# A change to a kernel

A Trainium2 kernel in raw Bass. Each change is traced through the code before it is run; then its result is given, and at the end why.

## The inputs

From the reference program:

~~~python
kernel_name = 'mk_cond_seq_d2_seqx_r2_47a4c6'
~~~

The reference program's inputs, by name, type and shape:

~~~text
x: float32 [8, 512, 512]
cond_2048: float32 [8, 1024]
mask_BxS_ik0: int32 [8, 512]
L0_cond_norm_scale: float32 [512]
L0_cond_norm_bias: float32 [512]
L0_cond_Wq: float32 [512, 512]
L0_cond_bq: float32 [512]
L0_cond_Wk: float32 [512, 512]
L0_cond_bk: float32 [512]
L0_cond_Wv: float32 [512, 512]
L0_cond_bv: float32 [512]
L0_cond_film_emb_W: float32 [1024, 1024]
L0_cond_film_emb_b: float32 [1024]
L0_cond_film_norm_scale: float32 [512]
L0_cond_film_norm_bias: float32 [512]
L0_cond_film_out_W: float32 [512, 512]
L0_cond_film_out_b: float32 [512]
L1_cond_ln1_g: float32 [512]
L1_cond_ln1_b: float32 [512]
L1_cond_Wqkv: float32 [512, 1536]
L1_cond_bqkv: float32 [1536]
L1_cond_Wproj: float32 [512, 512]
L1_cond_bproj: float32 [512]
L1_cond_W_ada: float32 [1024, 1536]
L1_cond_b_ada: float32 [1536]
L1_cond_W_in: float32 [512, 2048]
L1_cond_W_conv: float32 [1024, 1, 4]
L1_cond_b_conv: float32 [1024]
L1_cond_W_x: float32 [1024, 96]
L1_cond_W_dt: float32 [64, 1024]
L1_cond_b_dt: float32 [1024]
L1_cond_A_log: float32 [1024, 16]
L1_cond_D_param: float32 [1024]
L1_cond_W_out: float32 [1024, 512]
L1_cond_ln2_g: float32 [1024]
L1_cond_ln2_b: float32 [1024]
L1_cond_W_full: float32 [1024, 512]
L1_cond_b_full: float32 [512]
~~~

## The kernel

This version passes the check below. Parts that the changes do not touch are left out, as marked.

~~~python
from contextlib import ExitStack
import numpy as np
import concourse.bass as bass
from concourse import mybir
ALU = mybir.AluOpType
ACT = mybir.ActivationFunctionType
F32 = mybir.dt.float32
I32 = mybir.dt.int32
AX = mybir.AxisListType.X
P = 128
B, T, D, E = 8, 512, 512, 1024
TT, DC, EC = T // P, D // P, E // P
H0, DH0 = 16, 32
H1, DH1 = 8, 64
DI, N, RANK, TAPS = 1024, 16, 64, 4
IC = DI // P
XD = RANK + 2 * N
EPS = 1e-5
EXP_AND_LN = "natural_log_exp_and_others"
LN_NEAR_1 = "natural_log"
MASKED = -float(2 ** 100)
VECTORS = [
# ... lines 23 to 28 left out
COL, NCOL = {}, 0
# ... lines 30 to 33 left out
NCUR = VALID + TT
class Link:
    def __init__(self, eng, sem, per):
        self.eng, self.sem, self.per = eng, sem, per
    def begin(self, b, n=0):
        self.base, self.n = b * self.per, n
    def __call__(self, ins):
        ins.then_inc(self.sem, 1)
        self.n += 1
        self.eng.wait_ge(self.sem, self.base + self.n)
    def end(self):
        assert self.n == self.per, (self.n, self.per)
class Ring:
    def __init__(self, banks, full, emptied, order):
        self.banks, self.full, self.emptied = banks, full, emptied
        self.place = {key: i for i, (key, _) in enumerate(order)}
        counts = dict.fromkeys(emptied, 0)
        self.left = []
        for _, who in order:
            counts[who] += 1
            self.left.append((emptied[who], counts[who]))
    def bank(self, *key):
        return self.banks[self.place[key] % len(self.banks)]
    def at(self, *key):
        return self.place[key] + 1
    def done(self, *key):
        return self.left[self.place[key]]
    def wait_free(self, pe, *key):
        i = self.place[key] - len(self.banks)
        if i >= 0:
            pe.wait_ge(*self.left[i])
def build(nc, a, out):
    ctx = ExitStack()
    with ctx:
        def sem(name, c=ctx):
            return c.enter_context(nc.semaphore(name))
        def sb(name, shape, dt=F32, c=ctx):
            return c.enter_context(nc.sbuf_tensor(name, shape, dt))
        x1_d = nc.dram_tensor("x1_d", (B, T, D), F32, kind="Internal").ap()
        xm_d = nc.dram_tensor("xm_d", (B, P, DC, T), F32, kind="Internal").ap()
        attn_d = nc.dram_tensor("attn_d", (B, T, D), F32, kind="Internal").ap()
        gate_d = nc.dram_tensor("gate_d", (B, D), F32, kind="Internal").ap()
        b_d = nc.dram_tensor("b_d", (B, N, T), F32, kind="Internal").ap()
        diag_d = nc.dram_tensor("diag_d", (2, P, IC // 2, TAPS, P), F32, kind="Internal").ap()
        space = ctx.enter_context(nc.psum_tensor("bank", [P, 8, 512], F32))
        bank = [space[:, i, :] for i in range(8)]
# ... lines 80 to 85 left out
        def col(name, c):
            return cols[:, COL[name] + c:COL[name] + c + 1]
# ... lines 88 to 100 left out
        def load(eng, name):
            return eng.dma_start(W[name], a[name].rearrange("(c p) n -> p c n", p=P))
        def load_wide(eng, name):
            src = {"xr": a["L1_cond_W_in"][:, 0:DI], "z": a["L1_cond_W_in"][:, DI:2 * DI],
                   "out": a["L1_cond_W_out"], "full": a["L1_cond_W_full"]}[name]
            eng.dma_start(wide[name], src.rearrange("(c p) n -> p c n", p=P)).then_inc(arrived[name], 16)
        with early:
            X = sb("X", [P, TT, D], c=early)
# ... lines 109 to 111 left out
def setup(nc, a, bank, ident, cols, bq8, aneg, convw, per_batch, gate_d, diag_d, X, load, arrived):
    ctx = ExitStack()
    with ctx:
        def sem(name):
            return ctx.enter_context(nc.semaphore(name))
        def sb(name, shape, dt=F32):
            return ctx.enter_context(nc.sbuf_tensor(name, shape, dt))
# ... lines 119 to 161 left out
            def _(pool):
                nc.gpsimd.memset(zeros[:], 0.0).then_inc(zeroed, 1)
                pool.wait_ge(zeroed, 1)
                nc.gpsimd.affine_select(out=ident[:], in_=zeros[:], compare_op=ALU.not_equal, fill=1.0, base=0,
                                        pattern=[[-1, P]], channel_multiplier=1).then_inc(ident_done, 1)
                pool.wait_ge(ident_done, 1)
                pool.wait_ge(par_in, 32)
                for c in range(IC):
                    for k in range(TAPS):
                        nc.gpsimd.tensor_tensor(diag[:, c, k, :], ident[:], convw[:, c, k:k + 1].to_broadcast([P, P]), ALU.mult).then_inc(diag_done, 1)
            @block.scalar
            def _(act):
                act.dma_start(aneg[:], a["L1_cond_A_log"].rearrange("(c p) n -> p c n", p=P)).then_inc(par_in, 16)
                act.dma_start(convw[:], a["L1_cond_W_conv"].rearrange("(c p) o k -> p c (o k)", p=P)).then_inc(par_in, 16)
                act.dma_start(wada[:], a["L1_cond_W_ada"].rearrange("(c p) n -> p c n", p=P)).then_inc(ada_in, 16)
                act.dma_start(ada_bias[:], a["L1_cond_b_ada"].rearrange("(o n) -> o n", o=1).to_broadcast([B, 3 * D])).then_inc(ada_in, 16)
                act.wait_ge(cond_in, 16)
                nc.scalar.activation(scond[:], cond[:], ACT.Silu).then_inc(silu_done, 1)
                act.wait_ge(par_in, 32)
                nc.scalar.activation(aneg[:], aneg[:], ACT.Exp).then_inc(a_exp, 1)
# ... lines 182 to 241 left out
def attend(nc, a, bank, ident, cols, col, bq8, per_batch, x1_d, xm_d, attn_d, X, W, load, load_wide, arrived):
    ctx = ExitStack()
    with ctx:
        def sem(name):
            return ctx.enter_context(nc.semaphore(name))
        def sb(name, shape, dt=F32):
            return ctx.enter_context(nc.sbuf_tensor(name, shape, dt))
        wqkv, wproj = W["L1_cond_Wqkv"], W["L1_cond_Wproj"]
        bias = {k: sb(f"bias_{k}", [P, D]) for k in ("q", "v", "film", "proj")}
        H = sb("H", [P, TT, D])
        NT = sb("NT", [P, DC, T])
        KT = sb("KT", [P, DC, T])
        Q = sb("Q", [P, TT, D])
        QT = KT
        V = sb("V", [P, TT, D])
        ATT = sb("ATT", [P, DC, P])
# ... lines 258 to 263 left out
        XM = sb("XM", [P, DC, T])
        Q2, K2 = sb("Q2", [P, DC, T]), sb("K2", [P, DC, T])
        V2 = sb("V2", [P, TT, D])
        PR = sb("PR", [P, 2, 2, TT, T])
        PT = sb("PT", [P, 2, 2, T])
        nsmax, rsum, rrec = (sb(k, [P, 2, TT, 2]) for k in ("nsmax", "rsum", "rrec"))
        OUT = PR[:, 0, 0]
# ... lines 271 to 289 left out
        PAIRS = H1 // 2
# ... lines 291 to 293 left out
        O_V, O_PV, O_P = 0, TT, TT + PAIRS
# ... lines 295 to 299 left out
        SLOTS = 1 + H1 * TT
        def l0_alone(l0, n):
            for g in range(SLOTS):
                l0(n, g)
# ... lines 304 to 306 left out
                def load_mask(n):
                    sp.wait_ge(mbias_done, n)
                    sp.dma_start(mask[:], a["mask_BxS_ik0"][bass.ds(n, 1), :].to_broadcast([P, T])).then_inc(mask_in, 16)
                def load_x(n):
                    stored, normed = n * 16, n * TT
                    sp.wait_ge(x1_out, stored)
                    sp.wait_ge(x1hat, normed)
                    sp.dma_start(X[:], a["x"][n].rearrange("(t p) d -> p t d", p=P)).then_inc(x_in, 16)
                def store_l0(n):
                    sp.wait_ge(m1_done, n * M1 + M1)
                    sp.dma_start(x1_d[n].rearrange("(t p) d -> p t d", p=P), X[:]).then_inc(x1_out, 16)
                    sp.wait_ge(t1_done, n * T1 + T1)
                    sp.dma_start(xm_d[n], XM[:]).then_inc(xm_out, 16)
                def store_l1(b):
                    sp.wait_ge(o_done, b * O + O)
                    sp.dma_start(attn_d[b].rearrange("(t p) d -> p t d", p=P), OUT).then_inc(attn_out, 16)
# ... lines 323 to 345 left out
                def l0(n):
                    pool.wait_ge(t1_done, n * T1)
                    nc.gpsimd.tensor_copy(cur[:], per_batch[:, n, :]).then_inc(cur_done, 1)
                    for t in range(TT):
                        pool.wait_ge(xhat, n * TT + t + 1)
                        nc.gpsimd.tensor_tensor(X[:, t, :], X[:, t, :], bias["film"][:], ALU.add).then_inc(xb_done, 1)
                def normalise(b, hp, t):
                    pool.wait_ge(rec_done, (b * PAIRS + hp) * TT + t + 1)
                    for e in range(2):
                        p = PR[:, hp % 2, e, t, :]
                        nc.gpsimd.tensor_tensor(p, p, rrec[:, hp % 2, t, e:e + 1].to_broadcast([P, T]), ALU.mult).then_inc(pnorm, 1)
# ... lines 357 to 369 left out
                def inv_std(n, i):
                    act.wait_ge(ln_var, n * 3 + i + 1)
                    nc.scalar.activation(rt[:], veps[:], ACT.Ln).then_inc(ln_ln, 1)
                    act.wait_ge(ln_ln, n * 3 + i + 1)
                    nc.scalar.activation(rs[:], rt[:], ACT.Exp, scale=-0.5).then_inc(ln_r0, 1)
# ... lines 375 to 429 left out
                    def probabilities(hp, t):
                        for e in range(2):
                            act.wait_ge(smax, b * SC + (hp * TT + t) * 2 + e + 1)
                            if hp >= 2 and t == 0:
                                act.wait_ge(pt_full, b * PTN + (hp - 1) * 2 * TT)
                            if hp == 0 and b:
                                act.wait_ge(attn_out, b * 16)
                            nc.scalar.activation(PR[:, hp % 2, e, t, :], sc_bank[e][:], ACT.Exp, bias=nsmax[:, hp % 2, t, e:e + 1],
                                                 accum_out=rsum[:, hp % 2, t, e:e + 1]).then_inc(pexp, 1)
                    def head_out(hp):
                        act.wait_ge(pv_done, (b * PAIRS + hp + 1) * TT)
                        nc.scalar.activation(Q2[:, hp, :], o_bank[:], ACT.Identity, bias=col("L1_cond_bqkv", 2 * DC + hp)).then_inc(o_done, 1)
# ... lines 442 to 465 left out
                def variance(src):
                    for t in range(TT):
                        last = nc.vector.bn_stats(stats[:, t, :], src[:, t, :])
                    link0(last)
                    nc.vector.memset(spare[:], 0.0)
                    for t in range(TT):
                        last = nc.vector.bn_aggr(mv[:, t, :], stats[:, t, :])
                    link0(last)
                    nc.vector.tensor_scalar(veps[:], mv[:, :, 1], EPS, None, ALU.add).then_inc(ln_var, 1)
                def norm(n, i, src, dst, ready):
                    dve.wait_ge(ln_r0, n * 3 + i + 1)
                    link0(nc.vector.tensor_tensor(rt[:], rs[:], rs[:], ALU.mult))
                    link0(nc.vector.scalar_tensor_tensor(out=rt[:], in0=rt[:], scalar=-0.5, in1=veps[:], op0=ALU.mult, op1=ALU.mult))
                    link0(nc.vector.scalar_tensor_tensor(out=rs[:], in0=rt[:], scalar=1.5, in1=rs[:], op0=ALU.add, op1=ALU.mult))
                    for t in range(TT):
                        nc.vector.tensor_scalar(dst[:, t, :], src[:, t, :], mv[:, t, 0:1], rs[:, t:t + 1],
                                                ALU.subtract, ALU.mult).then_inc(ready, 1)
                def l0_begin(n):
                    link0.begin(n)
                    dve.wait_ge(x_in, n * 16 + 16)
                    variance(X)
                    dve.wait_ge(t1_full, n * T1)
                    norm(n, 0, X, H, xhat)
# ... lines 489 to 558 left out
                    def score_max(hp, t):
                        for e in range(2):
                            dve.wait_ge(sc_full, b * SC + (hp * TT + t) * 2 + e + 1)
                            nc.vector.tensor_reduce(nsmax[:, hp % 2, t, e:e + 1], sc_bank[e][:], AX, ALU.max, negate=True).then_inc(smax, 1)
                    def invert(hp, t):
                        dve.wait_ge(pexp, b * SC + (hp * TT + t + 1) * 2)
                        nc.vector.reciprocal(rrec[:, hp % 2, t, :], rsum[:, hp % 2, t, :]).then_inc(rec_done, 1)
                    def turned(hp, k, e):
                        i = (hp * TT + k) * 2 + e
                        if hp * TT + k >= 2:
                            dve.wait_ge(pv_done, b * PAIRS * TT + hp * TT + k - 1)
                        dve.wait_ge(pt_full, b * PTN + i + 1)
                        nc.vector.tensor_copy(PT[:, k % 2, e, :], pt_bank[:]).then_inc(pt_done, 1)
# ... lines 572 to 588 left out
                            if n is not None:
                                l0(n, 2 + (hp * TT + k) * 2)
                    for t in range(TT):
                        dve.wait_ge(o_full, b * 2 * TT + TT + t + 1)
                        nc.vector.tensor_tensor(OUT[:, t, :], vp_bank[t % 2][:], bias["proj"][:], ALU.add).then_inc(o_done, 1)
                dve.wait_ge(bias_in, 4 * 16)
                dve.wait_ge(blocks_done, P // DH0)
                l0_begin(0)
                l0_alone(l0, 0)
                for b in range(B - 1):
                    l1(b, b + 1)
                l1(B - 1, None)
            @block.tensor
            def _(pe):
                def turn(dst, src, c):
                    for t in range(TT):
                        last = nc.tensor.transpose(dst[:, t * P:(t + 1) * P], src[:, t, c * P:(c + 1) * P], ident[:])
                    return last
                def product(dst, lhs, rhs):
                    for c in range(DC):
                        last = nc.tensor.matmul(dst[:], lhs(c), rhs(c), start=(c == 0), stop=(c == DC - 1))
                    return last
                def l0(n, g):
                    def m1_free(i):
                        pe.wait_ge(m1_done, n * M1 + max(i - 1, 0))
                    def turns(i):
                        pe.wait_ge(t1_done, n * T1 + i)
                    def t1_free(i):
                        pe.wait_ge(t1_done, n * T1 + max(i - 1, 0))
                    if S_TURN_X <= g < S_TURN_X + DC:
                        if g == S_TURN_X:
                            pe.wait_ge(xhat, n * TT + TT)
                        t1_free(T1_X + g - S_TURN_X)
                        turn(turn_bank[(g - S_TURN_X) % 2], H, g - S_TURN_X).then_inc(t1_full, 1)
                    if S_E <= g < S_E + TT:
                        t = g - S_E
                        if t == 0:
                            pe.wait_ge(knorm, n * DC + DC)
                        t1_free(T1_E + t)
                        for c in range(DC):
                            last = nc.tensor.transpose(turn_bank[t % 2][:, c * P:(c + 1) * P], KT[:, c, t * P:(t + 1) * P], ident[:])
                        last.then_inc(t1_full, 1)
                    if S_K <= g < S_K + DC:
                        c = g - S_K
                        if c == 0:
                            turns(T1_X + DC)
                        m1_free(M1_K + c)
                        product(m1_bank[c % 2], lambda k: W["L0_cond_Wk"][:, k, c * P:(c + 1) * P], lambda k: NT[:, k, :]).then_inc(m1_full, 1)
                    for s, i, w in ((S_Q, M1_Q, "L0_cond_Wq"), (S_V, M1_V, "L0_cond_Wv")):
                        if s <= g < s + TT:
                            t = g - s
                            m1_free(i + t)
                            product(m1_bank[t % 2], lambda k: NT[:, k, t * P:(t + 1) * P], lambda k: W[w][:, k, :]).then_inc(m1_full, 1)
                    if S_TURN_Q <= g < S_TURN_Q + DC // 2:
                        for c in range(2 * (g - S_TURN_Q), 2 * (g - S_TURN_Q) + 2):
                            if c == 0:
                                pe.wait_ge(qexp, n * TT + TT)
                            t1_free(T1_Q + c)
                            turn(turn_bank[c % 2], Q, c).then_inc(t1_full, 1)
                    if g == S_ATT:
                        turns(T1_Q + DC)
                        pe.wait_ge(m1_done, n * M1 + M1_ATT)
                        for c in range(DC):
                            f = slice(c * P, (c + 1) * P)
                            for s in range(TT):
                                last = nc.tensor.matmul(m1_bank[0][:, f], V[:, s, f], H[:, s, f], start=(s == 0), stop=(s == TT - 1))
                        last.then_inc(m1_full, 1)
                    if S_Y <= g < S_Y + TT // 2:
                        if g == S_Y:
                            pe.wait_ge(m1_done, n * M1 + M1_ATT + 1)
                        for t in range(2 * (g - S_Y), 2 * (g - S_Y) + 2):
                            m1_free(M1_Y + t)
                            for c in range(DC):
                                last = nc.tensor.matmul(m1_bank[(t + 1) % 2][:, c * P:(c + 1) * P], QT[:, c, t * P:(t + 1) * P],
                                                        ATT[:, c, :], start=True, stop=True)
                            last.then_inc(m1_full, 1)
                    if g == S_TURN_Y:
                        pe.wait_ge(yhat, n * TT + TT)
                        for c in range(DC):
                            t1_free(T1_Y + c)
                            turn(turn_bank[c % 2], H, c).then_inc(t1_full, 1)
                    if S_F <= g < S_F + TT:
                        t = g - S_F
                        if t == 0:
                            turns(T1_Y + DC)
                        m1_free(M1_F + t)
                        product(m1_bank[(t + 1) % 2], lambda k: NT[:, k, t * P:(t + 1) * P], lambda k: W["L0_cond_film_out_W"][:, k, :]).then_inc(m1_full, 1)
                    if S_TURN_X1 <= g < S_TURN_X1 + DC // 2:
                        if g == S_TURN_X1:
                            pe.wait_ge(x1hat, n * TT + TT)
                        for c in range(2 * (g - S_TURN_X1), 2 * (g - S_TURN_X1) + 2):
                            t1_free(T1_X1 + c)
                            turn(turn_bank[c % 2], H, c).then_inc(t1_full, 1)
                def l1(b, n):
                    pe.wait_ge(t1_done, (b + 1) * T1)
                    pe.wait_ge(o_done, b * O)
                    for i in range(2 * DC):
                        pe.wait_ge(t2_done, b * T2 + max(i - 1, 0))
                        product(qk_bank[i % 2], lambda k: wqkv[:, k, i * P:(i + 1) * P], lambda k: XM[:, k, :]).then_inc(t2_full, 1)
                    def scores(hp, t):
                        pe.wait_ge(pexp, b * SC + (hp * TT + t) * 2)
                        for e in range(2):
                            s = slice(e * DH1, e * DH1 + DH1)
                            nc.tensor.matmul(sc_bank[e][:], Q2[s, hp, t * P:(t + 1) * P], K2[s, hp, :],
                                             start=True, stop=True).then_inc(sc_full, 1)
                    def turns(hp, k, e):
                        pe.wait_ge(pnorm, b * SC + (hp + 1) * 2 * TT)
                        pe.wait_ge(pt_done, b * PTN + (hp * TT + k) * 2 + e)
                        for t in range(TT):
                            last = nc.tensor.transpose(pt_bank[:, t * P:(t + 1) * P], PR[:, hp % 2, e, t, k * P:(k + 1) * P], ident[:])
                        last.then_inc(pt_full, 1)
                    def weighted(hp, k):
                        pe.wait_ge(pt_done, b * PTN + (hp * TT + k + 1) * 2)
                        if k == 0:
                            pe.wait_ge(o_done, b * O + O_PV + hp)
                        for e in range(2):
                            f = slice((2 * hp + e) * DH1, (2 * hp + e + 1) * DH1)
                            last = nc.tensor.matmul(o_bank[e * DH1:(e + 1) * DH1, :], V2[:, k, f], PT[:, k % 2, e, :],
                                                    start=(k == 0), stop=(k == TT - 1))
                        last.then_inc(pv_done, 1)
                    pe.wait_ge(t2_done, (b + 1) * T2)
                    for t in range(TT):
                        scores(0, t)
                        pe.wait_ge(o_done, b * O + O_V + max(t - 1, 0))
                        product(vp_bank[t % 2], lambda k: XM[:, k, t * P:(t + 1) * P], lambda k: wqkv[:, k, 2 * D:3 * D]).then_inc(o_full, 1)
                    if n is not None:
                        l0(n, 0)
                    pe.wait_ge(o_done, b * O + O_V + TT)
                    for hp in range(PAIRS):
                        for k in range(TT):
                            if hp + 1 < PAIRS:
                                scores(hp + 1, k)
                            turns(hp, k, 0)
                            if n is not None:
                                l0(n, 1 + (hp * TT + k) * 2)
                            turns(hp, k, 1)
                            if hp or k:
                                weighted(*((hp, k - 1) if k else (hp - 1, TT - 1)))
                            if n is not None:
                                l0(n, 2 + (hp * TT + k) * 2)
                    weighted(PAIRS - 1, TT - 1)
                    pe.wait_ge(o_done, b * O + O_P)
                    for t in range(TT):
                        pe.wait_ge(o_done, b * O + O_P + max(t - 1, 0))
                        product(vp_bank[t % 2], lambda k: Q2[:, k, t * P:(t + 1) * P], lambda k: wproj[:, k, :]).then_inc(o_full, 1)
                pe.wait_ge(blocks_done, P // DH0)
                for name in ("L0_cond_Wk", "L0_cond_Wq", "L0_cond_Wv", "L0_cond_film_out_W"):
                    pe.wait_ge(arrived[name], 16)
                l0_alone(l0, 0)
                for name in ("L1_cond_Wqkv", "L1_cond_Wproj"):
                    pe.wait_ge(arrived[name], 16)
                for b in range(B - 1):
                    l1(b, b + 1)
                l1(B - 1, None)
def mix(nc, a, out, space, bank, ident, col, aneg, convw, x1_d, xm_d, attn_d, gate_d, b_d, diag_d, wide, load_wide, arrived):
    ctx = ExitStack()
    with ctx:
        def sem(name):
            return ctx.enter_context(nc.semaphore(name))
        def sb(name, shape, dt=F32):
            return ctx.enter_context(nc.sbuf_tensor(name, shape, dt))
        HC, UC = IC // 2, IC // 4
        UNITS, SLOTS, DEEP = 2 * N, 2 * N, 6
        TURNED, ADDED = (N + 1) * TT, (N - 1) * TT
        w_x = sb("w_x", [P, IC, XD])
        w_dt = sb("w_dt", [RANK, DI])
        bias_full = sb("bias_full", [P, D])
        gate = sb("gate", [P, D])
        XM = sb("XM2", [P, DC, T])
        U = sb("U", [P, IC, T])
        G = sb("G", [P, IC, T])
        ZS = sb("ZS", [P, 3, HC, T])
        delta = sb("delta", [P, IC, T])
        DU = sb("DU", [P, IC, T])
        brep = sb("brep", [P, 3, T])
        HS = sb("HS", [P, DEEP, UC, T])
        acc = sb("acc", [P, TT, HC * P])
        comb = sb("comb", [P, TT, 2 * D])
        e_abs = sb("e_abs", [P, HC, T])
        xdbl = sb("xdbl", [XD, T])
        C = sb("C", [P, 2, TT, N])
        stats = sb("stats2", [P, TT, 2, 6])
        mv, rs, rt, veps = sb("mv2", [P, TT, 2]), sb("rs2", [P, TT]), sb("rt2", [P, TT]), sb("veps2", [P, TT])
        nmr, minus1, spare = sb("nmr", [P, TT]), sb("minus1", [P, 1]), sb("spare2", [P, 1])
        small_in, bias_in, gate_in, xm_in = sem("small_in"), sem("b_full_in"), sem("gate_in"), sem("xm_in")
        attn_in, x1_in, out_done = ([sem(f"{k}{i}") for i in range(TT)] for k in ("attn_in", "x1_in", "out_done"))
        brep_in = [sem(f"brep_in{i}") for i in range(3)]
        b_out = sem("b_out")
        u_done, diag_in, pads_zero = sem("u_done"), [sem(f"diag_in{q}") for q in range(2)], sem("pads_zero")
        sp_abs, sp_exp, sp_w, sp_w1, sp_ln = sem("sp_abs"), sem("sp_exp"), sem("sp_w"), sem("sp_w1"), sem("sp_ln")
        corr_w, corr_done, delta_done, du_done = sem("corr_w"), sem("corr_done"), sem("delta_done"), sem("du_done")
        zeroed, ud_done, z_done = sem("zeroed"), sem("ud_done"), sem("z_done")
        dA_done, scanned, dbu_done = sem("dA_done"), sem("scanned"), sem("dbu_done")
        yt_full, sum_begun, acc_done, tot_done, g_done = sem("yt_full"), sem("sum_begun"), sem("acc_done"), sem("tot_done"), sem("g_done")
        ln_var, ln_ln, ln_r0, ln_done, chat = sem("ln2_var"), sem("ln2_ln"), sem("ln2_r0"), sem("ln2_done"), sem("chat")
        silu_done, gate_done, out_ready = sem("silu2_done"), sem("gate_done"), sem("out_ready")
        own_tail = sem("tail_dve")
        dA = space[:, 0:4, :].rearrange("p (s i) t -> p s i t", s=2)
        y_bank = bank[4:6]
        PE_XR = {0: 0, 1: 1, 2: 2, 4: 3, 5: 4, 6: 5, 8: 6, 9: 7}
        PE_CV = {1: 0, 2: 1, 3: 2, 5: 3, 6: 4, 7: 5, 9: 6, 10: 7}
        PE_Z = {10: 0, 11: 1, 14: 2, 20: 3, 22: 4, 23: 5, 25: 6, 26: 7}
        PE_XD = {12: 0, 13: 1}
        PE_DT1, PE_C = {15: 0, 16: 1, 18: 2, 19: 3}, 17
        PE_DT0 = {3: 4, 4: 5, 7: 6, 9: 7}
        PE_O = {1: (0, 0), 2: (0, 1), 5: (1, 0), 6: (1, 1), 14: (2, 0), 15: (2, 1), 20: (3, 0), 21: (3, 1)}
        PE_CT = {10: (0, 0), 11: (0, 1), 16: (1, 0), 17: (1, 1), 22: (2, 0), 23: (2, 1), 27: (3, 0), 28: (3, 1)}
        PE_F = {12: (0, 0), 13: (0, 1), 18: (1, 0), 19: (1, 1), 24: (2, 0), 25: (2, 1), 29: (3, 0), 30: (3, 1)}
        ACT_XR = {0: 0, 1: 1, 2: 2, 4: 3, 5: 4, 6: 5, 8: 6, 9: 7}
        ACT_CV = {1: 0, 2: 1, 3: 2, 5: 3, 6: 4, 7: 5, 9: 6, 10: 7}
        ACT_UD = {6: (4, 5), 7: (6, 7)}
        ACT_SILU_U = {9: (0, 1, 2, 3), 13: (4, 5, 6, 7)}
        ACT_Z = {12: 0, 14: 1, 16: 2, 23: 3, 25: 4, 26: 5, 28: 6, 29: 7}
        ACT_A1, ACT_LN1 = {17: 0, 18: 1, 21: 2, 22: 3}, {20: (0, 1), 24: (2, 3)}
        ACT_A0, ACT_LN0 = {6: 4, 7: 5, 10: 6, 11: 7}, {8: (4, 5), 14: (6, 7)}
        ACT_SILU_Z = {3: (0, 1, 2, 3), 16: (4, 5, 6, 7)}
        ACT_O = {5: 0, 9: 1, 18: 2, 24: 3}
        ACT_LN = {7: 0, 11: 1, 20: 2, 26: 3}
        ACT_NORM = {9: 0, 13: 1, 22: 2, 27: 3}
        ACT_CT = {12: (0, 0), 13: (0, 1), 18: (1, 0), 19: (1, 1), 24: (2, 0), 25: (2, 1), 29: (3, 0), 30: (3, 1)}
        ACT_OUT = {36: (0, 1, 2, 3)}
        DVE_XD, DVE_C = 14, 18
        DVE_STATS = {4: 0, 8: 1, 17: 2, 23: 3}
        DVE_NEWTON = {6: 0, 10: 1, 19: 2, 25: 3}
        DVE_F = {14: 0, 20: 1, 26: 2, 31: 3}
        POOL_CORR1, POOL_DELTA1 = {20: 0, 22: 1, 24: 2, 26: 3}, {21: 0, 23: 1, 25: 2, 27: 3}
        POOL_CORR0, POOL_DELTA0 = {9: 4, 11: 5, 15: 6, 17: 7}, {10: 4, 12: 5, 16: 6, 18: 7}
        POOL_OUT = {37: 0, 38: 1, 39: 2, 40: 3}
        SP_B, SP_OUT, SP_ATTN, SP_GATE, SP_XM = 16, 13, {11: 0, 12: 1, 14: 2, 16: 3}, 10, 1
        SP_X1 = {13: 0, 19: 1, 25: 2, 30: 3}
        SP_STORE = {38: 0, 39: 1, 40: 2, 41: 3}
        SP_XR, SP_Z, SP_D0, SP_D1, POOL_PADS = 24, 2, 19, 1, 19
        LAST = max(SP_STORE) + 1
        def front_uses(n, s):
            return ([((n, f"cv{PE_CV.get(s)}"), "act")] * (s in PE_CV) + [((n, f"xr{PE_XR.get(s)}"), "act")] * (s in PE_XR) + [((n, f"z{PE_Z.get(s)}"), "act")] * (s in PE_Z)
                    + [((n, "xd"), "dve")] * (PE_XD.get(s) == 0) + [((n, f"dt{PE_DT1.get(s)}"), "act")] * (s in PE_DT1)
                    + [((n, "C"), "dve")] * (s == PE_C))
        def tail_uses(p, s):
            return ([((p, f"o{t}"), "act") for t, k in [PE_O.get(s, (0, 1))] if k == 0]
                    + [((p, f"c{t}{'ab'[k]}"), "act") for t, k in [PE_CT.get(s, (0, 2))] if k < 2]
                    + [((p, f"f{t}"), "dve") for t, k in [PE_F.get(s, (0, 1))] if k == 0])
        def dt_uses(b, s):
            return [((b, f"dt{PE_DT0.get(s)}"), "act")] * (s in PE_DT0)
        order = [use for s in range(SLOTS) for use in front_uses(0, s)]
        for b in range(B):
            for s in range(SLOTS):
                order += (tail_uses(b - 1, s) if b else []) + dt_uses(b, s)
            for s in range(SLOTS):
                order += front_uses(b + 1, s) if b + 1 < B else []
        order += [use for s in range(SLOTS) for use in tail_uses(B - 1, s)]
        ring = Ring(bank[6:8], sem("ring_full"), {"act": sem("ring_act"), "dve": sem("ring_dve")}, order)
        def after(eng, s, value):
            if value > 0:
                eng.wait_ge(s, value)
        def place(u):
            return u // UNITS, u % UNITS // 2, u % 2
        def chunks(j, s):
            c = j % 2 * HC + s * UC
            return slice(c, c + UC)
        e_flat = e_abs[:].rearrange("p c t -> p (c t)")
        LONG = T + TAPS - 1
        def stage(c):
            return e_flat[:, c % 3 * LONG:(c % 3 + 1) * LONG]
        def diag(n, c):
            return ZS[:, (2 * n + c // HC) % 3, c % HC, :].rearrange("p (k m) -> p k m", m=P)
        def zs(n, c):
            return ZS[:, (2 * n + c // HC) % 3, c % HC, :]
        def w1(n, c):
            return ZS[:, (2 * n + 1 + c // HC) % 3, c % HC, :]
        with nc.Block() as block:
            @block.sync
            def _(sp):
                def load_xm(n):
                    sp.dma_start(XM[:], xm_d[n]).then_inc(xm_in, 16)
                def store_b(n):
                    sp.wait_ge(*ring.done(n, "xd"))
                    sp.dma_start(b_d[n], xdbl[RANK:RANK + N, :]).then_inc(b_out, 16)
                def load_row(m):
                    b, n = m // (2 * N), m % N
                    if m >= 2 * N * B:
                        return
                    if m % (2 * N) == 0:
                        sp.wait_ge(b_out, (b + 1) * 16)
                    after(sp, dbu_done, 2 * (m - 2))
                    sp.dma_start(brep[:, m % 3, :], b_d[b, n:n + 1, :].to_broadcast([P, T])).then_inc(brep_in[m % 3], 16)
                def weights(name, *key):
                    sp.wait_ge(ring.full, ring.at(*key))
                    load_wide(sp, name)
                def load_attn(p, t):
                    after(sp, out_ready, (p - 1) * TT + t + 1)
                    sp.dma_start(comb[:, t, D:2 * D], attn_d[p, t * P:(t + 1) * P, :]).then_inc(attn_in[t], 16)
                def load_diag(n, q):
                    if q == 0:
                        after(sp, corr_done, n * IC)
                    else:
                        after(sp, g_done, (2 * n - 1) * HC)
                    sp.dma_start(ZS[:, (2 * n + q) % 3], diag_d[q].rearrange("p c k m -> p c (k m)")).then_inc(diag_in[q], 16)
                def load_gate(p):
                    after(sp, out_ready, p * TT)
                    sp.dma_start(gate[:], gate_d[p:p + 1, :].to_broadcast([P, D])).then_inc(gate_in, 16)
                def front(n, s):
                    if s == SP_B:
                        store_b(n)
                def tail(p, s):
                    if s in SP_X1:
                        t = SP_X1[s]
                        sp.wait_ge(ring.full, ring.at(p, f"c{t}b"))
                        sp.dma_start(comb[:, t, D:2 * D], x1_d[p, t * P:(t + 1) * P, :]).then_inc(x1_in[t], 16)
                    if s in SP_STORE:
                        t = SP_STORE[s]
                        sp.wait_ge(out_ready, p * TT + t + 1)
                        sp.dma_start(out[p, t * P:(t + 1) * P, :], comb[:, t, 0:D]).then_inc(out_done[t], 16)
                def half0(b, p):
                    for s in range(SLOTS):
                        if s % 2 == 0:
                            load_row(b * 2 * N + s // 2 + 4)
                        if b and s == 0:
                            weights("full", b, "z7")
                        if b + 1 < B and s == SP_D0:
                            load_diag(b + 1, 0)
                        if b + 1 < B and s == SP_XM:
                            sp.wait_ge(ring.full, ring.at(b, "z7"))
                            load_xm(b + 1)
                        if p is not None:
                            tail(p, s)
                            if b + 1 < B and s == SP_XR:
                                weights("xr", p, "o3")
                def half1(b, n, p):
                    for s in range(SLOTS):
                        if s % 2 == 0:
                            load_row((b * 2 + 1) * N + s // 2 + 4)
                        if n is not None:
                            front(n, s)
                            if s == SP_D1:
                                load_diag(n, 1)
                            if s == SP_OUT:
                                weights("out", n, "xr7")
                            if p is not None and s == SP_Z:
                                weights("z", p, "f3")
                        if p is not None:
                            tail(p, s + SLOTS)
                        if s == SP_GATE:
                            load_gate(b)
                        if s in SP_ATTN:
                            load_attn(b, SP_ATTN[s])
                load_xm(0)
                load_diag(0, 0)
                load_diag(0, 1)
                sp.dma_start(w_x[:], a["L1_cond_W_x"].rearrange("(c p) n -> p c n", p=P)).then_inc(small_in, 16)
                sp.dma_start(w_dt[:], a["L1_cond_W_dt"]).then_inc(small_in, 16)
                sp.dma_start(bias_full[:], a["L1_cond_b_full"].rearrange("(o n) -> o n", o=1).to_broadcast([P, D])).then_inc(bias_in, 16)
                store_b(0)
                for m in range(4):
                    load_row(m)
                half0(0, None)
                for b in range(B - 1):
                    half1(b, b + 1, b - 1 if b else None)
                    half0(b + 1, b)
                half1(B - 1, None, B - 2)
                for s in range(LAST):
                    tail(B - 1, s)
                for t in range(TT):
                    sp.wait_ge(out_done[t], B * 16)
            @block.gpsimd
            def _(pool):
                def dbu(u):
                    if u >= 2 * B * UNITS:
                        return
                    j, n, s = place(u)
                    m = j * N + n
                    if u >= DEEP:
                        k, i, _ = place(u - DEEP)
                        pool.wait_ge(yt_full, k * TURNED + (i + 1) * TT)
                    if n == 0:
                        pool.wait_ge(du_done, j * HC + s * UC + UC)
                    if s == 0:
                        pool.wait_ge(brep_in[m % 3], (m // 3 + 1) * 16)
                    nc.gpsimd.tensor_tensor(HS[:, u % DEEP], DU[:, chunks(j, s), :], brep[:, m % 3, :].unsqueeze(1).to_broadcast([P, UC, T]),
                                            ALU.mult).then_inc(dbu_done, 1)
                def correct(n, c):
                    i = n * IC + c
                    pool.wait_ge(sp_w1, i + 1)
                    nc.gpsimd.tensor_tensor(w1(n, c), w1(n, c), e_abs[:, c % HC, :], ALU.subtract).then_inc(corr_w, 1)
                    pool.wait_ge(sp_ln, i + 1)
                    pool.wait_ge(corr_w, i + 1)
                    nc.gpsimd.tensor_tensor(DU[:, c, :], DU[:, c, :], w1(n, c), ALU.subtract).then_inc(corr_done, 1)
                def finish_delta(n, c):
                    i = n * IC + c
                    pool.wait_ge(corr_done, i + 1)
                    pool.wait_ge(*ring.done(n, f"dt{c}"))
                    nc.gpsimd.tensor_tensor(delta[:, c, :], DU[:, c, :], delta[:, c, :], ALU.add).then_inc(delta_done, 1)
                    pool.wait_ge(delta_done, i + 1)
                    pool.wait_ge(u_done, i + 1)
                    nc.gpsimd.tensor_tensor(DU[:, c, :], delta[:, c, :], U[:, c, :], ALU.mult).then_inc(du_done, 1)
                def front(n, s):
                    if s in POOL_CORR1:
                        correct(n, POOL_CORR1[s])
                    if s in POOL_DELTA1:
                        finish_delta(n, POOL_DELTA1[s])
                def pads(n):
                    pool.wait_ge(corr_done, n * IC)
                    nc.gpsimd.memset(e_flat[:, 0:3 * LONG].rearrange("p (i t) -> p i t", t=LONG)[:, :, 0:TAPS - 1], 0.0).then_inc(pads_zero, 1)
                def tail(p, s):
                    if s in POOL_OUT:
                        t = POOL_OUT[s]
                        pool.wait_ge(gate_in, (p + 1) * 16)
                        pool.wait_ge(silu_done, p * TT + t + 1)
                        nc.gpsimd.tensor_tensor(comb[:, t, 0:D], comb[:, t, 0:D], gate[:], ALU.mult).then_inc(gate_done, 1)
                        pool.wait_ge(gate_done, p * TT + t + 1)
                        pool.wait_ge(x1_in[t], (p + 1) * 16)
                        nc.gpsimd.tensor_tensor(comb[:, t, 0:D], comb[:, t, 0:D], comb[:, t, D:2 * D], ALU.add).then_inc(out_ready, 1)
                def half0(b, p):
                    for s in range(SLOTS):
                        dbu(b * 2 * UNITS + s + 4)
                        if s in POOL_CORR0:
                            correct(b, POOL_CORR0[s])
                        if s in POOL_DELTA0:
                            finish_delta(b, POOL_DELTA0[s])
                        if s == POOL_PADS and b + 1 < B:
                            pads(b + 1)
                        if p is not None:
                            tail(p, s)
                def half1(b, n, p):
                    for s in range(SLOTS):
                        if n is not None:
                            front(n, s)
                        dbu((b * 2 + 1) * UNITS + s + 4)
                        if p is not None:
                            tail(p, s + SLOTS)
# ... lines 1018 to 1030 left out
            def _(act):
                def decay(u):
                    if u >= 2 * B * UNITS:
                        return
                    j, n, s = place(u)
                    if n == 0:
                        act.wait_ge(du_done, j * HC + s * UC + UC)
                    after(act, scanned, u - 1)
                    for i in range(UC):
                        c = j % 2 * HC + s * UC + i
                        last = nc.scalar.activation(dA[:, s, i, 1:T], delta[:, c, 1:T], ACT.Exp, scale=aneg[:, c, n:n + 1])
                    last.then_inc(dA_done, 1)
# ... lines 1043 to 1057 left out
                def log1p(n, pair):
                    act.preload_act_table_set(LN_NEAR_1)
                    for c in pair:
                        after(act, dbu_done, (2 * (n - 1) + c // HC + 1) * UNITS)
                        nc.scalar.activation(DU[:, c, :], e_abs[:, c % HC, :], ACT.Ln, bias=1.0).then_inc(sp_ln, 1)
                    act.preload_act_table_set(EXP_AND_LN)
                def set_sum(j):
                    b = j // 2
                    act.wait_ge(*ring.done(b, "C"))
                    for t in range(TT):
                        act.wait_ge(yt_full, j * TURNED + t + 1)
                        nc.scalar.activation(acc[:, t, :], y_bank[t % 2][:], ACT.Identity, scale=C[:, b % 2, t, 0:1]).then_inc(sum_begun, 1)
                def silu_z(n, pair):
                    for c in pair:
                        act.wait_ge(*ring.done(n, f"z{c}"))
                        nc.scalar.activation(zs(n, c), zs(n, c), ACT.Silu).then_inc(z_done, 1)
                    act.preload_act_table_set(EXP_AND_LN)
                def skip(b, s):
                    if s in ACT_UD:
                        for c in ACT_UD[s]:
                            if b:
                                act.wait_ge(ring.full, ring.at(b - 1, "f3"))
                            nc.scalar.activation(G[:, c, :], U[:, c, :], ACT.Identity, scale=col("L1_cond_D_param", c)).then_inc(ud_done, 1)
                def front(n, s):
                    if s in ACT_SILU_U:
                        for c in ACT_SILU_U[s]:
                            act.wait_ge(*ring.done(n, f"cv{c}"))
                            nc.scalar.activation(U[:, c, :], U[:, c, :], ACT.Silu).then_inc(u_done, 1)
                        act.preload_act_table_set(EXP_AND_LN)
                    if s in ACT_CV:
                        c = ACT_CV[s]
                        act.wait_ge(ring.full, ring.at(n, f"cv{c}"))
                        after(act, du_done, (n - 1) * IC + c + 1)
# ... lines 1091 to 1094 left out
                        nc.scalar.activation(U[:, c, :], ring.bank(n, f"cv{c}")[:], ACT.Identity, bias=col("L1_cond_b_conv", c)).then_inc(
                            ring.emptied["act"], 1)
                    if s in ACT_XR:
                        c = ACT_XR[s]
                        act.wait_ge(ring.full, ring.at(n, f"xr{c}"))
                        if c == 0:
# ... lines 1101 to 1103 left out
                        nc.scalar.activation(stage(c)[:, TAPS - 1:LONG], ring.bank(n, f"xr{c}")[:], ACT.Identity).then_inc(ring.emptied["act"], 1)
                    if s in ACT_Z:
                        c = ACT_Z[s]
                        act.wait_ge(ring.full, ring.at(n, f"z{c}"))
                        after(act, g_done, (2 * n + c // HC - 2) * HC)
# ... lines 1109 to 1112 left out
                        nc.scalar.activation(zs(n, c), ring.bank(n, f"z{c}")[:], ACT.Identity).then_inc(ring.emptied["act"], 1)
                    if s in ACT_A1:
                        softplus(n, ACT_A1[s])
                    if s in ACT_LN1:
                        log1p(n, ACT_LN1[s])
                def tail(p, s):
                    if s in ACT_O:
# ... lines 1120 to 1160 left out
                def half1(b, n, p):
                    for s in range(SLOTS):
                        decay((b * 2 + 1) * UNITS + s + 2)
                        if s == 1:
                            set_sum(b * 2 + 1)
                        if p is not None:
                            tail(p, s + SLOTS)
                        skip(b, s)
                        if n is not None:
                            front(n, s)
# ... lines 1171 to 1184 left out
            def _(dve):
                link_tail = Link(dve, own_tail, 5 * TT)
                def scan(u):
                    if u >= 2 * B * UNITS:
                        return
                    dve.wait_ge(dA_done, u + 1)
                    dve.wait_ge(dbu_done, u + 1)
                    h = HS[:, u % DEEP].rearrange("p i t -> p (i t)")
                    nc.vector.tensor_tensor_scan(h, dA[:, u % 2].rearrange("p i t -> p (i t)"), h, 0.0, ALU.mult, ALU.add).then_inc(scanned, 1)
                def add(j, n, pair):
                    for t in pair:
                        dve.wait_ge(yt_full, j * TURNED + n * TT + t + 1)
                        nc.vector.scalar_tensor_tensor(out=acc[:, t, :], in0=y_bank[t % 2][:], scalar=C[:, j // 2 % 2, t, n:n + 1], in1=acc[:, t, :],
                                                       op0=ALU.mult, op1=ALU.add).then_inc(acc_done, 1)
# ... lines 1199 to 1216 left out
                def front(n, s):
                    if s == DVE_XD:
                        dve.wait_ge(ring.full, ring.at(n, "xd"))
                        after(dve, b_out, n * 16)
                        nc.vector.tensor_copy(xdbl[:], ring.bank(n, "xd")[0:XD, :]).then_inc(ring.emptied["dve"], 1)
                    if s == DVE_C:
                        dve.wait_ge(ring.full, ring.at(n, "C"))
                        nc.vector.tensor_copy(C[:, n % 2], ring.bank(n, "C")[:, 0:TT * XD].rearrange("p (t x) -> p t x", x=XD)[:, :, RANK + N:XD]).then_inc(
                            ring.emptied["dve"], 1)
# ... lines 1226 to 1249 left out
                def step(j, s):
                    scan(j * UNITS + s + 2)
                    if s >= 2:
                        add(j, s // 2, (s % 2 * 2, s % 2 * 2 + 1))
                    if s == 0 and j:
                        total(j - 1, (0, 1))
                        total(j - 1, (2, 3))
                def half0(b, p):
                    for s in range(SLOTS):
                        step(b * 2, s)
                        if p is not None:
                            tail(p, s)
                def half1(b, n, p):
                    for s in range(SLOTS):
                        step(b * 2 + 1, s)
                        if p is not None:
                            tail(p, s + SLOTS)
                        if n is not None:
                            front(n, s)
# ... lines 1269 to 1287 left out
            def _(pe):
                def product(dst, lhs, rhs, part, of):
                    for c in part:
                        last = nc.tensor.matmul(dst, lhs(c), rhs(c), start=(c == 0), stop=(c == of - 1))
                    return last
                def y_free(j, k):
                    if k < 2:
                        after(pe, g_done, (j - 1) * HC + 3 + k)
                    elif k < TT + 2:
                        pe.wait_ge(sum_begun, j * TT + k - 1)
                    else:
                        pe.wait_ge(acc_done, j * ADDED + k - TT - 1)
                def turn(j, n, pair):
                    pe.wait_ge(scanned, j * UNITS + 2 * n + 2)
                    for t in pair:
                        y_free(j, n * TT + t)
                        for i in range(HC):
                            h = HS[:, (j * UNITS + 2 * n + i // UC) % DEEP, i % UC, t * P:(t + 1) * P]
                            last = nc.tensor.transpose(y_bank[t % 2][:, i * P:(i + 1) * P], h, ident[:])
                        last.then_inc(yt_full, 1)
                def total(j):
                    pe.wait_ge(acc_done, (j + 1) * ADDED)
                    for i in range(HC):
                        if i >= 2:
                            pe.wait_ge(g_done, j * HC + i - 1)
                        for t in range(TT):
                            last = nc.tensor.transpose(y_bank[i % 2][:, t * P:(t + 1) * P], acc[:, t, i * P:(i + 1) * P], ident[:])
                        last.then_inc(yt_full, 1)
                def front(n, s):
                    if s in PE_CV:
                        c = PE_CV[s]
                        if c % HC == 0:
                            pe.wait_ge(diag_in[c // HC], (n + 1) * 16)
# ... lines 1321 to 1326 left out
                    if s in PE_XR:
# ... lines 1328 to 1332 left out
                        product(ring.bank(n, f"xr{c}")[:], lambda k: wide["xr"][:, k, c * P:(c + 1) * P], lambda k: XM[:, k, :],
                                range(DC), DC).then_inc(ring.full, 1)
                    if s in PE_Z:
                        c = PE_Z[s]
                        if c == 0:
                            pe.wait_ge(arrived["z"], max(n, 1) * 16)
                        ring.wait_free(pe, n, f"z{c}")
                        product(ring.bank(n, f"z{c}")[:], lambda k: wide["z"][:, k, c * P:(c + 1) * P], lambda k: XM[:, k, :],
                                range(DC), DC).then_inc(ring.full, 1)
                    if s in PE_XD:
                        k = PE_XD[s]
                        pe.wait_ge(u_done, n * IC + (k + 1) * HC)
                        if k == 0:
# ... lines 1346 to 1348 left out
                        if k == 1:
                            last.then_inc(ring.full, 1)
                    if s in PE_DT1:
                        dt(n, PE_DT1[s])
                    if s == PE_C:
                        ring.wait_free(pe, n, "C")
                        for t in range(TT):
                            last = nc.tensor.transpose(ring.bank(n, "C")[:, t * XD:(t + 1) * XD], xdbl[:, t * P:(t + 1) * P], ident[0:XD, 0:XD])
                        last.then_inc(ring.full, 1)
                def dt(n, c):
                    if c == 0:
                        pe.wait_ge(*ring.done(n, "xd"))
                    ring.wait_free(pe, n, f"dt{c}")
                    nc.tensor.matmul(ring.bank(n, f"dt{c}")[:], w_dt[:, c * P:(c + 1) * P], xdbl[0:RANK, :], start=True, stop=True).then_inc(ring.full, 1)
# ... lines 1363 to 1394 left out
                def step(j, s):
                    if s == 0:
                        if j:
                            total(j - 1)
                        turn(j, 0, (0, 1))
                        turn(j, 0, (2, 3))
                    if s >= 2:
                        turn(j, s // 2, (s % 2 * 2, s % 2 * 2 + 1))
                def half0(b, p):
                    for s in range(SLOTS):
                        step(b * 2, s)
                        if p is not None:
                            tail(p, s)
                        if s in PE_DT0:
                            dt(b, PE_DT0[s])
                def half1(b, n):
                    if n is not None:
                        front(n, 0)
                    for s in range(SLOTS):
                        step(b * 2 + 1, s)
                        if n is not None and s:
                            front(n, s)
# ... lines 1417 to 1427 left out
_INS = ["x", "cond_2048", "mask_BxS_ik0"] + ["L0_cond_" + k for k in (
# ... lines 1429 to 1431 left out
def kernel(**inputs):
# ... lines 1433 to 1438 left out
    for name in _INS:
        v = _np.ascontiguousarray(inputs[name])
        arrays[f"in_{name}"] = v
        aps[name] = nc.dram_tensor(f"in_{name}", v.shape, _mybir.dt.from_np(v.dtype), kind="ExternalInput").ap()
    out = nc.dram_tensor("out", (B, T, D), F32, kind="ExternalOutput").ap()
# ... lines 1444 to 1447 left out
~~~

## The check

Each version is built for the chip and then run in the instruction-level simulator with its race detector on. The run must end, and the outputs must be finite and agree with the reference within bounds. A version can fail by a data race, a semaphore race, a deadlock, NaN or inf, wrong values, a read of memory that it has not written, or a refusal by the build. The simulator fills memory that was never written with NaN and refuses most reads of bytes that still belong to an earlier tile.

## Change 1, to the kernel above

~~~diff
--- before.py
+++ after.py
@@ -786,20 +786,20 @@
         dA = space[:, 0:4, :].rearrange("p (s i) t -> p s i t", s=2)
         y_bank = bank[4:6]
         PE_XR = {0: 0, 1: 1, 2: 2, 4: 3, 5: 4, 6: 5, 8: 6, 9: 7}
-        PE_CV = {1: 0, 2: 1, 3: 2, 5: 3, 6: 4, 7: 5, 9: 6, 10: 7}
-        PE_Z = {10: 0, 11: 1, 14: 2, 20: 3, 22: 4, 23: 5, 25: 6, 26: 7}
-        PE_XD = {12: 0, 13: 1}
-        PE_DT1, PE_C = {15: 0, 16: 1, 18: 2, 19: 3}, 17
+        PE_CV = {2: 0, 3: 1, 4: 2, 6: 3, 7: 4, 8: 5, 10: 6, 11: 7}
+        PE_Z = {12: 0, 13: 1, 15: 2, 21: 3, 22: 4, 23: 5, 25: 6, 26: 7}
+        PE_XD = {13: 0, 14: 1}
+        PE_DT1, PE_C = {16: 0, 17: 1, 19: 2, 20: 3}, 18
         PE_DT0 = {3: 4, 4: 5, 7: 6, 9: 7}
         PE_O = {1: (0, 0), 2: (0, 1), 5: (1, 0), 6: (1, 1), 14: (2, 0), 15: (2, 1), 20: (3, 0), 21: (3, 1)}
         PE_CT = {10: (0, 0), 11: (0, 1), 16: (1, 0), 17: (1, 1), 22: (2, 0), 23: (2, 1), 27: (3, 0), 28: (3, 1)}
         PE_F = {12: (0, 0), 13: (0, 1), 18: (1, 0), 19: (1, 1), 24: (2, 0), 25: (2, 1), 29: (3, 0), 30: (3, 1)}
-        ACT_XR = {0: 0, 1: 1, 2: 2, 4: 3, 5: 4, 6: 5, 8: 6, 9: 7}
-        ACT_CV = {1: 0, 2: 1, 3: 2, 5: 3, 6: 4, 7: 5, 9: 6, 10: 7}
+        ACT_XR = {1: 0, 2: 1, 3: 2, 5: 3, 6: 4, 7: 5, 9: 6, 10: 7}
+        ACT_CV = {3: 0, 4: 1, 5: 2, 7: 3, 8: 4, 9: 5, 11: 6, 12: 7}
         ACT_UD = {6: (4, 5), 7: (6, 7)}
-        ACT_SILU_U = {9: (0, 1, 2, 3), 13: (4, 5, 6, 7)}
-        ACT_Z = {12: 0, 14: 1, 16: 2, 23: 3, 25: 4, 26: 5, 28: 6, 29: 7}
-        ACT_A1, ACT_LN1 = {17: 0, 18: 1, 21: 2, 22: 3}, {20: (0, 1), 24: (2, 3)}
+        ACT_SILU_U = {10: (0, 1, 2, 3), 13: (4, 5, 6, 7)}
+        ACT_Z = {14: 0, 15: 1, 17: 2, 23: 3, 25: 4, 26: 5, 28: 6, 29: 7}
+        ACT_A1, ACT_LN1 = {18: 0, 19: 1, 22: 2, 23: 3}, {21: (0, 1), 25: (2, 3)}
         ACT_A0, ACT_LN0 = {6: 4, 7: 5, 10: 6, 11: 7}, {8: (4, 5), 14: (6, 7)}
         ACT_SILU_Z = {3: (0, 1, 2, 3), 16: (4, 5, 6, 7)}
         ACT_O = {5: 0, 9: 1, 18: 2, 24: 3}
@@ -807,11 +807,11 @@
         ACT_NORM = {9: 0, 13: 1, 22: 2, 27: 3}
         ACT_CT = {12: (0, 0), 13: (0, 1), 18: (1, 0), 19: (1, 1), 24: (2, 0), 25: (2, 1), 29: (3, 0), 30: (3, 1)}
         ACT_OUT = {36: (0, 1, 2, 3)}
-        DVE_XD, DVE_C = 14, 18
+        DVE_XD, DVE_C = 15, 19
         DVE_STATS = {4: 0, 8: 1, 17: 2, 23: 3}
         DVE_NEWTON = {6: 0, 10: 1, 19: 2, 25: 3}
         DVE_F = {14: 0, 20: 1, 26: 2, 31: 3}
-        POOL_CORR1, POOL_DELTA1 = {20: 0, 22: 1, 24: 2, 26: 3}, {21: 0, 23: 1, 25: 2, 27: 3}
+        POOL_CORR1, POOL_DELTA1 = {21: 0, 23: 1, 25: 2, 27: 3}, {22: 0, 24: 1, 26: 2, 28: 3}
         POOL_CORR0, POOL_DELTA0 = {9: 4, 11: 5, 15: 6, 17: 7}, {10: 4, 12: 5, 16: 6, 18: 7}
         POOL_OUT = {37: 0, 38: 1, 39: 2, 40: 3}
         SP_B, SP_OUT, SP_ATTN, SP_GATE, SP_XM = 16, 13, {11: 0, 12: 1, 14: 2, 16: 3}, 10, 1
~~~

### Trace

1. The diff, in order.
- `PE_CV`, `PE_Z`, `PE_XD`, `PE_DT1`, `PE_C`: TensorE slots of `front`. They touch ring banks `bank[6:8]` and `ring.full`, and `front_uses` rebuilds `order` from them.
- `ACT_XR`, `ACT_CV`: evictions to `stage(c)` and `U`, both incrementing `ring.emptied["act"]`.
- `ACT_SILU_U`, `ACT_Z`: SiLU of `U` moves from slot 9 to 10. z evictions 0, 1, 2 move to 14, 15, 17, while `23: 3` onwards stays.
- `ACT_A1`, `ACT_LN1`: softplus to {18: 0, 19: 1, 22: 2, 23: 3}, log1p to 21 and 25.
- `DVE_XD, DVE_C`: 15 and 19, on `xdbl` and `C`.
- `POOL_CORR1`, `POOL_DELTA1`: each one slot later, on `w1`, `DU`, `delta`.

2. Ring order for n = 0 with the new tables. In each slot `front_uses` lists cv, xr, z, xd, dt, C, the order used by TensorE's `front`. Slots 0 to 11 give xr0, xr1, cv0, xr2, cv1, cv2, xr3, xr4, cv3, xr5, cv4, cv5, xr6, xr7, cv6, cv7, which are places 0 to 15. Then come z0 at 16, z1 at 17, xd at 18, z2 at 19, dt0 at 20, dt1 at 21, C at 22, dt2 at 23, dt3 at 24, z3 at 25, z4 at 26. `PE_XD` slots 13 and 14 have no other ring use between them, so the single xd increment keeps its place.

3. Does ScalarE empty the xr and cv entries in that order? Its `front` tests SILU_U, CV, XR, Z, A1, LN1. Slot 1 gives xr0, 2 xr1, 3 cv0 then xr2, 4 cv1, 5 cv2 then xr3, 6 xr4, 7 cv3 then xr5, 8 cv4, 9 cv5 then xr6, 10 xr7, 11 cv6, 12 cv7. All sixteen agree with step 2, and `ring_act` counts 1 to 16 belong to the right entries.

4. Can this stretch lock? cv0 at place 2 needs xr0 emptied (ScalarE slot 1), and xr2 needs xr1 (slot 2). ScalarE slot 3 needs cv0 and xr2, which TensorE issues in its slot 2. In the middle, cv3 at place 8 needs xr3 (ScalarE slot 5), and TensorE issues it in slot 6. At the end cv7 needs xr7 (ScalarE slot 10). No backward cycle appears. The staging guards around `stage(c)` are partly left out and are not guessed at.

5. U and xd. `ACT_SILU_U` slot 10 waits for cv0 to cv3, the last emptied in slot 7. Slot 13 waits for cv4 to cv7, the last emptied in slot 12. `pe.wait_ge(u_done, n * IC + (k + 1) * HC)` at TensorE slots 13 and 14 needs 4 and then 8 for n = 0, supplied by those two. xd needs z0 emptied, at ScalarE slot 14. VectorE slot 15 then copies `xdbl`, and dt0 at TensorE slot 16 waits on `ring.done(n, "xd")`. This closes.

6. Late ScalarE entries: is the order of dt3 and z3 still place order? Slots 14, 15 and 17 empty z0, z1, z2, making `ring_act` 17, 18, 19. Softplus 0, 1 and 2 in slots 18, 19 and 22 make 20, 21, 22; `order` names "act" as the emptier of dt. Slot 23 now holds both `ACT_Z[23] = 3` and `ACT_A1[23] = 3`. The code tests `if s in ACT_Z:` before `if s in ACT_A1:`, so z3 is emptied before dt3. Before the change softplus 3 was in slot 22, ahead of z3. The order is now reversed.

7. Does z3 wait for something that stops this, making a deadlock? ScalarE waits `ring.full` for z3, place 25, value 26. TensorE's `ring.wait_free(pe, n, "z3")` looks two places back, at dt2, which needs `ring_act` 22, already given in slot 22. TensorE issues dt3 in slot 20 and z3 in slot 21 without dt3 being emptied, because the ring has two banks. So ScalarE gets z3 and continues; no deadlock here.

8. What does z3's eviction signal? `nc.scalar.activation(zs(n, c), ring.bank(n, f"z{c}")[:], ACT.Identity).then_inc(ring.emptied["act"], 1)` takes `ring_act` from 22 to 23. In `Ring`, 23 is the count recorded for dt3 and 24 the one for z3. TensorE slot 22 runs `ring.wait_free(pe, n, "z4")`: place 26 minus 2 is 24, dt3, so it waits for 23. That is met by z3's eviction, while dt3 has not been emptied.

9. Which memory is hit? dt3 has place 24 and z4 place 26, both even, so both use `bank[6]`; z3 uses `bank[7]`. `product(ring.bank(n, "z4")[:], ...)` writes `bank[6]` while softplus 3 still has to read dt3 there. The body of `softplus` is left out, but `order` makes ScalarE the one that empties dt3, so its read of that bank follows the z3 activation in ScalarE's program.

10. Could another wait order z4 after that read? In `half1`, TensorE's `step` at slot 22 waits on `scanned` up to `j * UNITS + 24`, so u = 23 in the half. Its decay is issued by ScalarE in slot 21 (`s + 2`), before softplus 3 in slot 23. That orders nothing after the dt3 read. The printed z branch has no other wait than `arrived["z"]` for c == 0. The Trainium skill's PSUM page says that a TensorE write and a ScalarE read in one bank and quadrant at once raise a collision, with wrong data for the reader. Nothing orders these two.

11. Remaining places. C at place 22 needs dt0 (ScalarE slot 18), and dt3 needs C emptied (VectorE slot 19), which follows TensorE slot 18. z5 needs count 24, reached after softplus 3. Pool's `correct` at slots 21, 23, 25 and 27 follows log1p at 21 and 25 in slot order, and `finish_delta` follows each by one slot. `ring.done(n, "dt3")` in `finish_delta` is also met too early, but the wait on `corr_done` stands behind the log1p that comes after softplus. SP's `weights("out", n, "xr7")` at slot 13 follows TensorE slot 9. No deadlock is found in these.

12. The deciding fault is the swap in ScalarE's slot 23. The count that should mean dt3 is emptied arrives from z3, and z4's matmuls overwrite `bank[6]` unordered against softplus 3. It holds for every n that the `front` covers. Corrupted delta values would follow on some schedules, but the missing ordering is there on every schedule, so the forecast is a data race on a PSUM bank.

Verdict before the run: it fails with a data race (chance of passing: 4 in 100).

### Result

The version failed with a data race.

~~~text
PsumBankConflict: PSUM bank conflict (core 0): PE WRITE(bank) and the earlier Activation READ(bank) both use PSUM bank 6, partitions 0-31, and nothing orders them: the earlier instruction is Activation instruction #681 and engine PE is only synchronized with Activation instructions through #679.
Prior Instruction I-13226 : ACT Activation out=[dt.float32@delta_set+1536:[[4096, 128], [1, 512]]] in=[dt.float32@bank_set+3072:[[4096, 128], [1, 512]], dt.float32@cols_set+51:[[80, 128], [1, 1]], 1, 0] func=ActivationFunctionType.Relu  update:S[ring_act]++1
Current Instruction I-22069 :  PE Matmult wait:S[ring_act]>=23 out=[dt.float32@bank_set+3072:[[4096, 128], [1, 512]]] in=[dt.float32@XM2_set:[[2048, 128], [1, 512]], dt.float32@w_l0_set+4608:[[8192, 128], [1, 128]]] start_tensor_calc=True stop_tensor_calc=False tile_size=(128, 128) tile_position=(0, 0) 
~~~

## Trying a fix

Steps 6, 8 and 9 found this fault: the message's Activation #681, a Relu reading bank 6, is softplus 3's read of dt3, and the PE Matmult waiting for `ring_act` >= 23 is z4, released by z3's eviction. Steps 6, 8 and 9 show the fault in the counts. With `order` as it stands, the repair tried here is to evict dt3 before z3; moving z3 in `ACT_Z` keeps the later softplus slots.

~~~diff
--- before.py
+++ after.py
@@ -799,5 +799,5 @@
         ACT_UD = {6: (4, 5), 7: (6, 7)}
         ACT_SILU_U = {10: (0, 1, 2, 3), 13: (4, 5, 6, 7)}
-        ACT_Z = {14: 0, 15: 1, 17: 2, 23: 3, 25: 4, 26: 5, 28: 6, 29: 7}
+        ACT_Z = {14: 0, 15: 1, 17: 2, 24: 3, 25: 4, 26: 5, 28: 6, 29: 7}
         ACT_A1, ACT_LN1 = {18: 0, 19: 1, 22: 2, 23: 3}, {21: (0, 1), 25: (2, 3)}
         ACT_A0, ACT_LN0 = {6: 4, 7: 5, 10: 6, 11: 7}, {8: (4, 5), 14: (6, 7)}
~~~

Slot 23 now empties dt3 as count 23 and slot 24 empties z3 as 24, matching places 24 and 25. TensorE's z5 in slot 23 then waits for ScalarE slot 24, whose decay needs only VectorE's scan of slot 22, supplied by TensorE turns through slot 21; no cycle. A risk remains in the left-out waits before z4: log1p of chunks 2 and 3 now follows z4 within slot 25, which would lock if z4 waited for all four corrections. Chance of passing: 85 in 100.

The patched version passed the check.

The run confirms that evicting z3 in slot 24, behind softplus 3, satisfies the simulator; it was not run on a chip. The patch cures the fault: z4's wait again stands behind dt3's read. It gives up one slot of z3's place and leaves the rest of the change standing. The forecast's lock before z4 was a guess at left-out lines, and it did not occur. The printed tables show no second swap to mend.

## Why change 1 failed

The deciding rule comes from the code: one shared count names an entry only if evictions run in `order`. Before the change softplus 3 stood in slot 22 and z3 in 23, so the counts meant what `order` says. A chip would be exposed too: the Trainium skill's PSUM page has a TensorE write meeting a ScalarE read in one bank and quadrant raise a collision and mostly give the reader wrong data. No chip run is shown.

The trace in hindsight. Steps 6 to 9 decided it, and they hold.

Step 9 inferred the left-out `softplus` read from `order`; the message settles it, with an Activation that reads the bank and increments `ring_act`. Step 4 left the `stage(c)` guards open; the patched version keeps those slots and passes in the simulator, so they do not fail there. Step 11's early meeting of `ring.done(n, "dt3")` is gone in the patched version, where softplus 3 gives the count recorded for dt3.

To carry over. When slot tables are shifted and several kinds of eviction share one counting semaphore, list the consumer's evictions in program order, including the order of tests within a slot, and compare them with the order from which the counts were computed.
